# A change to a kernel

A Trainium2 kernel in raw Bass for eight cores. Each change is traced through the code before it is run; then its result is given, and at the end why.

## The inputs

The reference program's inputs, by name, type and shape, before any split over the cores:

~~~text
x: float32 [32, 64, 128]
ctx_1024: float32 [32, 1601, 128]
L0_xattn_Wq: float32 [128, 128]
L0_xattn_bq: float32 [128]
L0_xattn_Wk: float32 [128, 128]
L0_xattn_bk: float32 [128]
L0_xattn_Wv: float32 [128, 128]
L0_xattn_bv: float32 [128]
L0_xattn_Wo: float32 [128, 128]
L0_attn_w_qkv: float32 [128, 384]
L0_attn_b_qkv: float32 [384]
L0_attn_a_q: float32 [8, 16]
L0_attn_b_q: float32 [16, 8]
L0_attn_a_v: float32 [8, 16]
L0_attn_b_v: float32 [16, 8]
L0_attn_w_proj: float32 [128, 128]
L0_attn_b_proj: float32 [128]
L0_ffn_gate_w: float32 [8, 128]
L0_ffn_w1: float32 [8, 512, 128]
L0_ffn_w2: float32 [8, 128, 512]
L0_ffn_w3: float32 [8, 512, 128]
~~~

## The kernel

This version passes the check below. Parts that the changes do not touch are left out, as marked.

~~~python
from contextlib import ExitStack
import concourse.bass as bass
from concourse import mybir
import numpy as np
F32 = mybir.dt.float32
BF16 = mybir.dt.bfloat16
U32 = mybir.dt.uint32
I32 = mybir.dt.int32
ALU = mybir.AluOpType
ACT = mybir.ActivationFunctionType
AX = mybir.AxisListType
CORES = 8
B_ALL, N, C = 32, 64, 128
B = B_ALL // CORES
M = 1601
H, D = 16, 8
T = B * N
TILES = T // 128
PAIRS = H // 2
GROUPS = 2
GP = PAIRS // GROUPS
MT = -(-M // 128)
MPAD = MT * 128
# ... lines 24 to 27 left out
SLOT_STEP = 8
CELL = 64
MAX_ROWS = [6, 7, 14]
CUTS = [(0, 402), (402, 400), (802, 400), (1202, 399)]
NCUT = len(CUTS)
UC = GP * NCUT
# ... lines 34 to 61 stand in the diff
HT = HID // 128
EPS = 1e-5
ROOT_BITS = float(0x5f3759df)
ROOT_STEPS = 3
ROOT_OPS = 2 + 3 * ROOT_STEPS - 1
SCALE = float(D) ** -0.5
# ... lines 68 to 75 stand in the diff
STAGES = ["turn", "q", "k", "v", "s0", "s1", "w0", "w1", "values", "project", "turn again", "gate"]
STAGE = {name: n for n, name in enumerate(STAGES)}
A_FROM = GROUPS * (B // TILES) + 1
# ... lines 79 to 91 left out
BASE = [("WqT0", 128), ("WkT0", 128), ("bq0", 1), ("bk0", 1), ("block_heads", 2)]
# ... lines 93 to 97 left out
    return sum(w for _, w in pack)
def column(pack, name):
    at = 0
# ... lines 101 to 104 left out
INS = {
    "x": (T, C), "ctxT": (B, C, M), "first": (128, width(FIRST)), "base": (128, width(BASE)),
    "cross": (128, width(CROSS)),
    "self": (128, width(SELF)), "lora": (R, width(LORAS)),
    "W1T": (C, EXPERTS, HID), "W3T": (C, EXPERTS, HID), "W2T": (128, EXPERTS, HT, C),
}
def neighbour(b, g, k):
# ... lines 112 to 121 stand in the diff
    u = GROUPS * b + g
    chunks = [(u + 1, n) for n in range(ahead(u + 1), UC)] + [(u + 2, n) for n in range(ahead(u + 2))]
# ... lines 124 to 130 stand in the diff
        for g in range(GROUPS):
            order += [c for c in s1_chunks(b, g) if c]
    return order
S1_NUMBER = {c: n for n, c in enumerate(s1_order())}
def s1_bank(n):
    banks = FIRST_BANKS if n < UC else S1_BANKS
    return banks[n % len(banks)]
def s1_before(n):
    return max((i + 1 for i in range(n) if s1_bank(i) == s1_bank(n)), default=0)
def values_at():
    at, kept = {}, []
    for pair in range(MT * GROUPS * B // 2):
# ... lines 143 to 149 left out
def uses():
    out = [("m", 0, 0)]
    for b in range(B):
        for g in range(GROUPS):
            for s in range(MT):
                if (c := k_at(b, g, s)) is not None:
                    out.append(("k", b + 2, c))
                if g == 1 and s in V_AT and b + 1 < B:
# ... lines 158 to 164 stand in the diff
                out += [("a", 0, STAGE[n]) for n in SHARED if STAGE_AT[n] == MT * (GROUPS * b + g - A_FROM) + s]
# ... lines 166 to 175 stand in the diff
        return where.enter_context(nc.sbuf_tensor(name, shape, dt))
    def sem(name):
        return ctx.enter_context(nc.semaphore(name))
    def wait(eng, s, v):
        if v > 0:
            eng.wait_ge(s, v)
    def unit(b, g):
        return GROUPS * b + g
    def there(b, g=0):
        return 0 <= b < B
# ... lines 186 to 188 left out
        for name, at in STAGE_AT.items():
# ... lines 190 to 200 left out
    with ctx:
        x_all = sb("x_all", [128, TILES, C])
        first = sb("first_sb", [128, width(FIRST)])
        base = sb("base_sb", [128, width(BASE)])
# ... lines 205 to 209 left out
        def of_first(n):
            return first[:, column(FIRST, n)]
# ... lines 212 to 217 left out
        def of_base(n):
            return base[:, column(BASE, n)]
# ... lines 220 to 233 left out
        xnT = sb("xnT", [128, T])
        bo = sb("bo", [128, C])
        mxc = sb("mxc", [128, 2, GP, NCUT])
# ... lines 237 to 242 left out
        lwq = sb("lwq", [128, HG, BLOCKS, 32])
# ... lines 244 to 249 left out
        V2 = sb("V2", [128, B, PAIRS, 32])
# ... lines 251 to 264 left out
        Kpart = sb("Kpart", [128, 2, 3, M], BF16, where=early)
        Krest = sb("Krest", [128, NCUT, CUTS[0][1]], where=early)
        Qst = sb("Qst", [128, PAIRS, T], BF16, where=early)
        Kst = sb("Kst", [128, 2, PAIRS, MPAD], BF16, where=early)
        V = sb("V", [128, 2, MT, PAIRS, 32], where=early)
# ... lines 270 to 284 left out
        ps = ctx.enter_context(nc.psum_tensor("ps", [128, 8, 512], F32))
        psS2 = ps[:, 3:6, :]
        psO = ps[:, 6, :]
        psM = ps[:, 7, :]
        def k_bank(b, c):
            return psM if b >= 2 else ps[:, front_bank("k", b, c), :]
        def v_bank(b, c):
# ... lines 292 to 307 stand in the diff
        made = sem("made")
        warm_made = sem("warm_made")
        qst_made = sem("qst_made")
        nmp_made = sem("nmp_made")
        pads = sem("pads")
        ln_stat = sem("ln_stat")
        ln_std = sem("ln_std")
        root = sem("root")
        ln_tr = sem("ln_tr")
        ln_ev = sem("ln_ev")
        proj = sem("proj")
# ... lines 319 to 324 left out
        q0_proj = sem("q0_proj")
        q0_ev = sem("q0_ev")
        kmid_done = sem("kmid_done")
        kf_done = sem("kf_done")
        khi1_done = sem("khi1_done")
# ... lines 330 to 332 left out
        krest2_done = sem("krest2_done")
        kmid2_done = sem("kmid2_done")
        klo_done = sem("klo_done")
        bank_full = sem("bank_full")
        v_done = sem("v_done")
        s1_done = sem("s1_done")
        max_done = sem("max_done")
# ... lines 340 to 391 left out
        def inverse_deviations(eng, n):
            k = (n - 1) // 2
            y, x, t = (a[:, k:k + 1] for a in (rstd, var_eps, newton))
            done = ROOT_OPS * (n - 1)
            for step in range(ROOT_STEPS):
                eng.wait_ge(root, done + 3 * step + 2)
                eng.tensor_scalar(t, y, y, x, ALU.mult, ALU.mult).then_inc(root, 1)
                eng.wait_ge(root, done + 3 * step + 3)
                eng.tensor_scalar(t, t, -0.5, 1.5, ALU.mult, ALU.add).then_inc(root, 1)
                eng.wait_ge(root, done + 3 * step + 4)
                eng.tensor_tensor(y, y, t, ALU.mult).then_inc(root if step < ROOT_STEPS - 1 else ln_stat, 1)
            eng.wait_ge(ln_stat, 4 * n + 3)
        block = ctx.enter_context(nc.Block())
        @block.sync
        def _(sp):
# ... lines 407 to 419 stand in the diff
                for s in range(SLOTS):
                    sp.dma_start(Qst[s::SLOT_STEP, :, :], qparts[:, Q_PART[s], :]).then_inc(qall_in, 16)
            def k_slots(b, g, parts=(0, 1, 2)):
                for s in range(SLOTS):
                    if K_PART[s] in parts:
                        sp.dma_start(Kst[s::SLOT_STEP, b % 2, GP * g:GP * g + GP, 0:M],
                                     Kpart[group_rows(g), b % 2, K_PART[s], :]).then_inc(kst_in[b % 2][g], 16)
            def k_stack(b):
                sp.wait_ge(klo_done, NCUT * (b + 1))
# ... lines 429 to 438 stand in the diff
            k_slots(0, 0, (2,))
# ... lines 440 to 445 stand in the diff
            sp.wait_ge(klo_done, 2 * NCUT)
            k_slots(1, 0, (2,))
            k_slots(1, 1)
            sp.dma_start(selfw[:], t["self"]).then_inc(self_in, 16)
            sp.dma_start(lora[:], t["lora"]).then_inc(self_in, 16)
            sp.wait_ge(bank_full, 1 + USE["v", 0, NV - 1])
            sp.dma_start(ctx_of[3], t["ctxT"][3]).then_inc(ctx_in[3], 16)
            k_stack(2)
            sp.wait_ge(s2_done, pairs_with(0))
            sp.dma_start(W3T[:], t["W3T"]).then_inc(ffn_in, 16)
            k_stack(3)
            sp.wait_ge(bank_full, 1 + USE["v", 2, NV - 1])
            sp.dma_start(W1T[:], t["W1T"]).then_inc(ffn_in, 16)
            sp.wait_ge(bank_full, 1 + USE["v", B - 1, NV - 1])
            for done in kst_in[0]:
                sp.wait_ge(done, 2 * 16 * SLOTS)
            sp.dma_start(W2T[:], t["W2T"]).then_inc(ffn_in, 16)
            for k in range(TILES):
                sp.wait_ge(y_done, 1 + max(j for j, (e, tiles) in enumerate(JOBS) if k in tiles))
                sp.dma_start(out[128 * k:128 * k + 128], x_all[:, k, :]).then_inc(o_out, 16)
            sp.wait_ge(o_out, 16 * TILES)
        @block.gpsimd
# ... lines 468 to 491 stand in the diff
            def k_high(b, c):
                at, w = CUTS[c]
                n = NCUT * (b - 2) + c
                if c == 0:
                    for done in kst_in[b % 2]:
                        pool.wait_ge(done, 16 * SLOTS)
                pool.wait_ge(kf_done, NCUT * (b - 1) + c + 1)
                high, rest = Kpart[:, b % 2, 0, at:at + w], rest_of(b, c)
                nc.gpsimd.tensor_copy(high, rest).then_inc(khi2_done, 1)
# ... lines 501 to 506 stand in the diff
                pool.wait_ge(den_done, 3 * u + 3)
                nc.gpsimd.tensor_tensor(On[:, g, :], O[:, g, :], den[:, g, :], ALU.mult).then_inc(norm_done, 1)
                pool.wait_ge(norm_done, u + 1)
# ... lines 510 to 520 left out
            def k_rest(b, c):
                at, w = CUTS[c]
                pool.wait_ge(khi1_done, NCUT * b + c + 1)
                rest = rest_of(b, c)
# ... lines 525 to 530 stand in the diff
            k_rest(1, 0)
            for c in range(1, NCUT):
# ... lines 533 to 539 stand in the diff
                p = P2[:, n % 2, :].rearrange("p (a k) -> p a k", k=N)
                nc.gpsimd.tensor_tensor(p, p, den2[:, n % 2, :].unsqueeze(2).broadcast_to((128, 8, N)), ALU.mult)\
                  .then_inc(c_norm, 1)
# ... lines 543 to 553 stand in the diff
                if b == B - 1:
                    for n in range(2):
                        weights(n)
                divide(b, 0)
            divide(B - 1, 1)
# ... lines 559 to 563 left out
        def _(pe):
            mm = nc.tensor.matmul
            def turn_tiles(n, bank):
                pe.wait_ge(ln_stat, 4 * n + 4)
                for k in norm_tiles(n):
                    at = 128 * (k - norm_tiles(n)[0])
                    last = nc.tensor.transpose(bank[:, at:at + 128], xn[:, k, :], ident)
                last.then_inc(ln_tr, 1)
            def bank(kind, b, c):
# ... lines 573 to 579 left out
                if last == "l":
                    read, count = ((lora_ev, 1), (wq2_done, 1), (lora_ev, 7), (lora_ev, 8))[cc]
                    pe.wait_ge(read, count)
# ... lines 583 to 586 left out
            def bank_in_front(kind, b, c):
                before = IN_RING.index((kind, b, c)) - 4
                if before >= 0:
                    last, bb, cc = IN_RING[before]
                    pe.wait_ge({("k", 0): krest0_done, ("k0", 0): k0_done, ("k", 1): kf_done}[last, bb], cc + 1)
# ... lines 592 to 599 stand in the diff
                at, w = CUTS[c]
                if b >= 2:
                    bank("k", b, c)
                else:
                    bank_in_front("k", b, c)
                if b and c == 0:
                    pe.wait_ge(ctx_in[b], 16)
                if b == 0 and c % HC == 0:
                    pe.wait_ge(ctx0_in[c // HC], 16)
                mm(k_bank(b, c)[:, 0:w], of_first("WkT"), ctx_of[b][:, at:at + w], start=True, stop=True)\
                    .then_inc(bank_full, 1)
            def v_chunk(b, c):
                if b:
                    bank("v", b, c)
                    pe.wait_ge(ctx_in[b], 16)
                else:
                    bank_in_front("v", 0, c)
                    if c == 0:
                        pe.wait_ge(cross_in, 16)
                for m in range(VT * c, min(VT * c + VT, MT)):
                    w = 128 if m < MT - 1 else LAST_ROWS
                    last = mm(v_bank(b, c)[0:w, 128 * (m - VT * c):128 * (m - VT * c) + 128],
                              ctx_of[b][:, 128 * m:128 * m + w], of_cross("WvT"), start=True, stop=True)
                last.then_inc(bank_full, 1)
            def first_s1(c):
                at, w = CUTS[c]
                for j in range(GP):
                    number = S1_NUMBER[0, 0, GP * c + j]
                    if j == 0:
                        pe.wait_ge(k0_done, c + 1)
                    if number == 0:
                        pe.wait_ge(q0_done, 1)
                    if number == FIRST_BANKS.index(7):
                        pe.wait_ge(proj_ev, 1)
                    wait(pe, max_done, s1_before(number))
                    block = slice(32 * j, 32 * j + 32)
                    mm(ps[:, s1_bank(number), 0:w], Q0[block, :], K0[block, at:at + w], start=True, stop=True)\
                        .then_inc(s1_done, 1)
            def s1(b, g, n):
                j, c = chunk_of(n)
                at, w = CUTS[c]
# ... lines 641 to 654 stand in the diff
                pe.wait_ge(nm_chain, 5 * unit(b, g) + 5)
                for j in range(GP):
                    swapped = j % 2 if b or g else 0
                    for h in range(2):
                        of = CELL * (h ^ swapped)
                        last = mm(psM[CELL * h:CELL * h + CELL, N * j:N * j + N], nmp[:, g, j, :], identb[:, of:of + CELL],
                                  start=True, stop=True)
# ... lines 662 to 675 stand in the diff
                                rows, at = CELL * h, GP * N * half + N * j
                                last = mm(psS2[k:k + KEYS, (2 * pair + h) % S2_BANKS, at:at + N],
                                          Kst[rows:rows + CELL, b % 2, GP * g + j, 128 * m + k:128 * m + k + KEYS],
                                          Qst[rows:rows + CELL, GP * g + j, N * b:N * b + N], start=True, stop=True)
                last.then_inc(s2_done, 1)
            def av(n):
                b, g, m = tile_of(n)
                if m == 0:
                    pe.wait_ge(v_done, NV * (b + 1))
                    pe.wait_ge(pads, FILLS.index(("V0", "V1")[b % 2]) + 1)
                    wait(pe, o_read, unit(b, g))
# ... lines 687 to 693 left out
            def project_out(b):
                bank("y", b, 0)
                pe.wait_ge(norm_done, unit(b, 1) + 1)
                r = N * (b % 2)
                for g in range(GROUPS):
                    for h in range(2):
                        last = mm(psM[r:r + N, 0:C], On[:, g, N * h:N * h + N], WoP[:, g, h, :],
                                  start=(g == 0 and h == 0), stop=(g == 1 and h == 1))
                last.then_inc(bank_full, 1)
            pe.wait_ge(warm_made, 1)
            for n in range(WARM):
# ... lines 705 to 731 stand in the diff
                    mm(psM[:, 0:128], of_cross("bv"), of_cross("WoT"), start=True, stop=True)
                    pe.wait_ge(self_in, 16 * 2)
                    mm(psM[:, 128:256], of_lora("aqT"), of_lora("bbq"), start=True, stop=True)
                    last = mm(psM[:, 256:384], of_lora("avT"), of_lora("bbv"), start=True, stop=True)
                if part == 1:
                    pe.wait_ge(lora_ev, 4)
                    last = mm(psM, of_self("wqT"), lwq[:].rearrange("p a b c -> p (a b c)"), start=True, stop=True)
# ... lines 739 to 744 left out
                if part == 3:
                    pe.wait_ge(lora_ev, 7)
                    last = mm(psM[:, 0:128], bv2[:], of_self("Wp"), start=True, stop=True)
                last.then_inc(bank_full, 1)
            def step(b, g):
                nxt = neighbour(b, g, 1)
                todo = s1_chunks(b, g)
                for m in range(MT):
# ... lines 753 to 762 stand in the diff
                    if g == 1 and m in V_AT and b + 1 < B:
                        v_chunk(b + 1, V_AT[m])
                    for tile in AV_AT.get(n, ()):
# ... lines 766 to 772 stand in the diff
                    if name := stage_at(late(b, g, m)):
                        stage(0, name)
            def stage(k, name):
                if k == 0 and name in SHARED:
                    bank("a", 0, STAGE[name])
                elif k == 0:
                    before = [n for n in STAGES[:STAGE[name]] if OWN_BANK.get(n) == OWN_BANK[name]]
                    pe.wait_ge(*(a_read(0, before[-1]) if before else (max_done, len(S1_NUMBER))))
                elif STAGE[name] < 2:
                    pe.wait_ge(max_done, len(S1_NUMBER))
                    pe.wait_ge(x1_done, B)
                else:
                    pe.wait_ge(*a_read(k, STAGES[STAGE[name] - 2]))
                to = a_bank(k, name)
# ... lines 787 to 789 left out
                elif name in ("q", "k"):
                    pe.wait_ge(ln_ev, 2 * k + 2)
                    w, done = (Wq2[:], q2_pe) if name == "q" else (of_self("wk"), k2_pe)
# ... lines 793 to 795 left out
                    last.then_inc(done, 1)
                elif name == "v":
                    pe.wait_ge(ln_ev, 2 * k + 2)
# ... lines 799 to 919 left out
        def _(act):
# ... lines 921 to 926 left out
            def evacuate(n, bank):
                act.wait_ge(ln_tr, n + 1)
                nc.scalar.activation(xnT[:, norm_columns(n)], bank[:, 0:128 * len(norm_tiles(n))], ACT.Copy)\
                  .then_inc(ln_ev, 1)
            def first_k_in(c):
                at, w = CUTS[c]
                act.wait_ge(bank_full, USE["k0", 0, c] + 1)
                nc.scalar.activation(K0[:, at:at + w], ps[:, front_bank("k0", 0, c), 0:w], ACT.Identity,
                                     bias=of_base("bk0")).then_inc(k0_done, 1)
            def k_in(b, c):
                at, w = CUTS[c]
                act.wait_ge(bank_full, USE["k", b, c] + 1)
                if b == 0:
                    nc.scalar.activation(Kpart[:, 0, 0, at:at + w], k_bank(0, c)[:, 0:w], ACT.Identity, bias=of_first("bk"))\
                      .then_inc(khi1_done, 1)
                    return
                if b > 1:
                    act.wait_ge(klo_done, NCUT * (b - 1) + c + 1)
                nc.scalar.activation(rest_of(b, c), k_bank(b, c)[:, 0:w], ACT.Identity, bias=of_first("bk"))\
                  .then_inc(kf_done, 1)
            def k_high(c):
                at, w = CUTS[c]
                act.wait_ge(kf_done, c + 1)
                nc.scalar.activation(Kpart[:, 1, 0, at:at + w], rest_of(1, c), ACT.Copy).then_inc(khi1_done, 1)
            def k_middle(b, c):
                at, w = CUTS[c]
                act.wait_ge(krest1_done if b else krest0_done, c + 1)
                nc.scalar.activation(Kpart[:, b, 1, at:at + w], rest_of(b, c), ACT.Copy).then_inc(kmid_done, 1)
            def v_in(b, c):
                n = min(VT, MT - VT * c)
                w = 128 if c < NV - 1 else LAST_ROWS
                act.wait_ge(bank_full, USE["v", b, c] + 1)
                if b >= 2 and c == 0:
                    act.wait_ge(av_done, MT * unit(b - 1, 0))
                nc.scalar.activation(V[0:w, b % 2, VT * c:VT * c + n, :, 0:16],
                                     v_bank(b, c)[0:w, 0:128 * n].rearrange("p (m a k) -> p m a k", a=PAIRS, k=16),
                                     ACT.Copy).then_inc(v_done, 1)
            def exp(n):
                act.wait_ge(s2_done, n // 2 + 1)
                wait(act, av_done, n // 2 * 2 + 2 - P_SLOTS)
                nc.scalar.activation(P[:, n % P_SLOTS, :], psS2[:, n % S2_BANKS, :], ACT.Exp).then_inc(exp_done, 1)
            def read_out(b, g):
                u = unit(b, g)
                act.wait_ge(av_done, MT * u + MT)
                wait(act, norm_done, u - 1)
                nc.scalar.activation(O[:, g, :], psO[:, 0:128], ACT.Copy).then_inc(o_read, 1)
            act.wait_ge(made, 1)
# ... lines 974 to 994 stand in the diff
                    last = nc.scalar.activation(K2[:, a, :], a_bank(k, "k")[:, 128 * a:128 * a + 128], ACT.Identity,
                                                bias=of_self("sbk")[:, a:a + 1])
                last.then_inc(k2_done, 1)
            def read(k, name):
                bank = a_bank(k, name)
# ... lines 1000 to 1009 left out
                elif name in ("w0", "w1") and k:
                    half = int(name == "w1")
                    act.wait_ge(c_tr, 2 * k + half + 1)
                    nc.scalar.activation(P2T[:, half, :], bank, ACT.Copy).then_inc(c_trv, 1)
# ... lines 1014 to 1022 left out
            for b in range(B):
                for g in range(GROUPS):
                    for m in range(MT):
                        prev, nxt = neighbour(b, g, -1), neighbour(b, g, 1)
# ... lines 1027 to 1046 left out
            def gate(n):
                act.wait_ge(h_pe, 2 * n + 1)
                wait(act, h_done, n - 1)
                nc.scalar.activation(sil[:, n % 2, :], ps[:, 1 + n % 2, :], ACT.Tanh, scale=0.5).then_inc(h_sil, 1)
# ... lines 1051 to 1077 left out
        @block.vector
        def _(dve):
            v = nc.vector
# ... lines 1081 to 1087 stand in the diff
                    dve.wait_ge(*((x1_done, 2 * k + 2) if n % 2 else (x2_done, k + 1)))
                for m in norm_tiles(n):
                    last = v.bn_stats(stats[:, m, :], x_all[:, m, :])
                last.then_inc(ln_stat, 1)
                dve.wait_ge(ln_stat, 4 * n + 1)
                for m in norm_tiles(n):
                    last = v.bn_aggr(mv[:, m, :], stats[:, m, :])
                last.then_inc(ln_stat, 1)
                if n:
                    y, x = rstd[:, k:k + 1], var_eps[:, k:k + 1]
                    done = ROOT_OPS * (n - 1)
                    dve.wait_ge(ln_stat, 4 * n + 2)
                    v.tensor_scalar(x, mv[:, k, 1:2], EPS, None, ALU.add).then_inc(root, 1)
                    dve.wait_ge(root, done + 1)
                    v.tensor_scalar(y.bitcast(I32), x.bitcast(I32), -0.5, ROOT_BITS, ALU.mult, ALU.add).then_inc(root, 1)
            def norm_rows(n):
                if n == 0:
                    dve.wait_ge(ln_std, 1)
                    v.reciprocal(rstd[:], std[:]).then_inc(ln_stat, 1)
                dve.wait_ge(ln_stat, 4 * n + 3)
# ... lines 1108 to 1110 left out
                last.then_inc(ln_stat, 1)
# ... lines 1112 to 1115 left out
            def queries():
                dve.wait_ge(proj, 1)
                v.tensor_scalar(qf[:], psM[:, 0:T], of_first("bq"), SCALE, ALU.add, ALU.mult).then_inc(proj_ev, 1)
            def first_queries():
                dve.wait_ge(q0_proj, 1)
                v.tensor_scalar(q0f, ps[:, 0, T:T + N], of_base("bq0"), SCALE, ALU.add, ALU.mult).then_inc(q0_ev, 1)
                dve.wait_ge(q0_ev, 1)
                v.tensor_tensor(Q0.rearrange("p (h q) -> p h q", h=2), q0f.unsqueeze(1).broadcast_to((128, 2, N)),
                                of_base("block_heads").unsqueeze(2).broadcast_to((128, 2, N)), ALU.mult).then_inc(q0_done, 1)
            def k_rest(c):
                at, w = CUTS[c]
# ... lines 1127 to 1136 stand in the diff
                q = Qst[:, GP * g:GP * g + GP, N * b:N * b + N]
                v.tensor_tensor(q, psM[:, 0:GP * N].rearrange("p (j q) -> p j q", j=GP), q, ALU.add).then_inc(max_rows, 1)
            def chunk_max(b, g, n):
                j, c = chunk_of(n)
                number = S1_NUMBER[b, g, n]
# ... lines 1142 to 1147 stand in the diff
                v.tensor_reduce(nmf[:, g, :], mxc[:, g, :, :], AX.X, ALU.max, negate=True).then_inc(nm_chain, 1)
                dve.wait_ge(nm_chain, 5 * u + 1)
                dve.wait_ge(nmp_made, 1)
                v.tensor_copy(nmp[:, g, :, MAX_ROWS[0]], nmf[:, g, :]).then_inc(nm_chain, 1)
                dve.wait_ge(nm_chain, 5 * u + 2)
                v.tensor_tensor(nmf[:, g, :], nmf[:, g, :], nmp[:, g, :, MAX_ROWS[0]], ALU.subtract).then_inc(nm_chain, 1)
                dve.wait_ge(nm_chain, 5 * u + 3)
                v.tensor_copy(nmp[:, g, :, MAX_ROWS[1]], nmf[:, g, :]).then_inc(nm_chain, 1)
                dve.wait_ge(nm_chain, 5 * u + 4)
                v.tensor_tensor(nmp[:, g, :, MAX_ROWS[2]], nmf[:, g, :], nmp[:, g, :, MAX_ROWS[1]], ALU.subtract).then_inc(nm_chain, 1)
            def sums_up(b, g, half):
# ... lines 1159 to 1163 left out
                columns = den[:, g, N * half:N * half + N]
                v.reciprocal(columns, columns).then_inc(den_done, 1)
            def residual(b):
                dve.wait_ge(bank_full, USE["y", b, 0] + 1)
                dve.wait_ge(bo_done, 2)
# ... lines 1169 to 1182 stand in the diff
                dve.wait_ge(bank_full, USE["l", 0, part] + 1)
                if part == 0:
                    v.tensor_copy(bo[:], psM[:, 0:128]).then_inc(bo_done, 1)
                    v.tensor_tensor(lw[:], psM[:, 128:384].rearrange("p (a c) -> p a c", a=2),
# ... lines 1187 to 1195 left out
                    dve.wait_ge(pads, len(FILLS))
                    v.tensor_copy(lwq[:, :, :, 0:D], lw[:, 0, :].rearrange("p (i a d) -> p a i d", i=BLOCKS, d=D))\
                     .then_inc(lora_ev, 1)
                if part == 2:
                    v.tensor_copy(Wv2[:].rearrange("p h (a d) -> p h a d", d=D),
                                  psM[:, 0:128].rearrange("p (a h d) -> p h a d", h=2, d=D)).then_inc(lora_ev, 1)
                    v.tensor_copy(bv2[:], psM[:, 128:256]).then_inc(lora_ev, 1)
                    v.tensor_scalar(SBQ2[:], psM[:, 256:256 + 2 * HG].rearrange("p (a k) -> p a k", k=2)[:, :, 0], SCALE,
                                    None, ALU.mult).then_inc(lora_ev, 1)
                if part == 3:
                    v.tensor_tensor(bo2[:], psM[:, 0:C], of_self("bp"), ALU.add).then_inc(lora_ev, 1)
            def add_bias(k):
                dve.wait_ge(ln_stat, 4 * (2 * k + 1) + 4)
                v.tensor_tensor(x_all[:, k, :], x_all[:, k, :], bo2[:], ALU.add).then_inc(bo_done, 1)
            def read(k, name):
                bank = a_bank(k, name)
# ... lines 1212 to 1216 left out
                elif name in ("s0", "s1"):
# ... lines 1218 to 1224 left out
                    v.tensor_tensor(P2[:, half, :].rearrange("p (a k) -> p a k", k=N), scores,
                                    nm2[:, half, :].unsqueeze(2).broadcast_to((128, 8, N)), ALU.add).then_inc(c_sub, 1)
                elif name in ("w0", "w1") and k == 0:
                    half = int(name == "w1")
                    dve.wait_ge(c_tr, half + 1)
                    v.tensor_copy(P2T[:, half, :], bank).then_inc(c_trv, 1)
                elif name == "turn again" and k == 0:
                    dve.wait_ge(ln_tr, 3)
                    v.tensor_copy(xnT[:, 0:128], bank[:, 0:128]).then_inc(ln_ev, 1)
                elif name == "values" and k == 0:
                    dve.wait_ge(c_av, 1)
                    v.tensor_copy(O2[:].rearrange("p g q -> p (g q)"), bank[:, 0:GROUPS * 128]).then_inc(c_o, 1)
                elif name == "project":
                    dve.wait_ge(c_y, k + 1)
                    dve.wait_ge(bo_done, 3 + k)
                    v.tensor_tensor(x_all[:, k, :], bank[:, 0:C], x_all[:, k, :], ALU.add).then_inc(x2_done, 1)
            def sums(n):
                dve.wait_ge(c_exp, n + 1)
                wait(dve, c_norm, n - 1)
# ... lines 1244 to 1247 left out
            def step(b, g):
                prev, nxt = neighbour(b, g, -1), neighbour(b, g, 1)
                todo = s1_chunks(b, g)
                for m in range(MT):
# ... lines 1252 to 1254 left out
                    for _ in range(s1_at(b, g)[m]):
                        if chunk := todo.pop(0):
                            chunk_max(*chunk)
                            if chunk[2] == UC - 1:
# ... lines 1259 to 1269 stand in the diff
                    for n, at in NORM_AT.items():
                        if at[0] == tile:
                            statistics(n)
# ... lines 1273 to 1281 left out
            def best_two(k):
                done = 10 * k
                dve.wait_ge(g_pe, k + 1)
                v.tensor_copy(gs[:, k, :], a_bank(k, "gate")[:, 0:EXPERTS]).then_inc(g_chain, 1)
                dve.wait_ge(g_chain, done + 1)
                v.max(top[:, k, :], gs[:, k, :]).then_inc(g_chain, 1)
                dve.wait_ge(g_chain, done + 2)
                v.max_index(topi[:, k, :], top[:, k, :], gs[:, k, :]).then_inc(g_chain, 1)
                dve.wait_ge(g_chain, done + 3)
                v.tensor_copy(topf[:, k, :], topi[:, k, :])
                v.tensor_tensor(tw[:, 0, k:k + 1], top[:, k, 1:2], top[:, k, 0:1], ALU.subtract).then_inc(g_chain, 1)
            def combine(k):
                done = 10 * k
                dve.wait_ge(g_exp, k + 1)
                v.tensor_scalar(tw[:, 2, k:k + 1], tw[:, 1, k:k + 1], 1.0, None, ALU.add).then_inc(g_chain, 1)
                dve.wait_ge(g_chain, done + 5)
                v.reciprocal(tw[:, 2, k:k + 1], tw[:, 2, k:k + 1]).then_inc(g_chain, 1)
                dve.wait_ge(g_chain, done + 6)
                v.tensor_tensor(tw[:, 3, k:k + 1], tw[:, 1, k:k + 1], tw[:, 2, k:k + 1], ALU.mult).then_inc(g_chain, 1)
                dve.wait_ge(g_chain, done + 7)
# ... lines 1302 to 1376 left out
def kernel(**inputs):
# ... lines 1378 to 1380 left out
    xa, at, ff = "L0_xattn_", "L0_attn_", "L0_ffn_"
    f = np.float32
    rows = np.arange(128)
# ... lines 1384 to 1401 left out
    parts = {
# ... lines 1403 to 1414 left out
        "gateT": a[ff + "gate_w"].T, "iota": np.tile(np.arange(EXPERTS, dtype=f), (128, 1)),
# ... lines 1416 to 1437 left out
~~~

## The check

Each version is built for the chip and then run in the instruction-level simulator with its race detector on. The run must end, and the outputs must be finite and agree with the reference within bounds. A version can fail by a data race, a semaphore race, a deadlock, NaN or inf, wrong values, a read of memory that it has not written, or a refusal by the build. The simulator fills memory that was never written with NaN and refuses most reads of bytes that still belong to an earlier tile.

## Change 1, to the kernel above

~~~diff
--- before.py
+++ after.py
@@ -34,28 +34,26 @@
 HALVES = 2
 HC = NCUT // HALVES
 HALF = [(CUTS[HC * h][0], sum(w for _, w in CUTS[HC * h:HC * h + HC])) for h in range(HALVES)]
-S1_AT = [[2, 0, 2, 0, 2, 0, 2, 0, 2, 0, 2, 0, 4], [0, 4, 0, 2, 0, 2, 0, 2, 0, 2, 0, 4, 0]]
-S1_AT_FIRST = [[4, 0, 2, 0, 4, 0, 4, 0, 2, 0, 0, 0, 0], [0, 4, 0, 4, 0, 4, 0, 4, 0, 2, 0, 2, 0],
-               [4, 0, 2, 0, 4, 0, 2, 0, 2, 0, 2, 0, 4]]
-S1_AHEAD = {1: 0, 2: 0, 3: 4}
-M_AT = 9
-M_AT_FIRST = 11
+S1_AT = [[0, 0, 4, 0, 4, 0, 4, 0, 4, 0, 0, 0, 0], [0, 3, 0, 3, 0, 3, 0, 4, 0, 3, 0, 2, 0],
+         [3, 0, 3, 0, 3, 0, 3, 0, 2, 0, 2, 0, 2], [0, 3, 0, 3, 0, 3, 0, 3, 0, 3, 0, 3, 0],
+         [3, 0, 3, 0, 2, 0, 2, 0, 3, 0, 2, 0, 3], [0, 3, 0, 3, 0, 2, 0, 3, 0, 2, 0, 3, 0],
+         [3, 0, 2, 0, 2, 0, 2, 0, 2, 0, 2, 0, 3], [0] * MT]
+S1_AHEAD = {1: 0, 2: 0, 3: 2, 4: 4, 5: 6}
+M_AT = [10, 12, 10, 11, 9, 9, 9]
 K_AT = {(0, 0): 0, (0, 3): 1, (0, 6): 2, (1, 0): 3}
-KMID_AT = {(0, 3): 0, (0, 6): 1, (0, 9): 2, (1, 3): 3}
-K_AT_FIRST = {(0, 3): 0, (0, 6): 1, (0, 9): 2, (1, 0): 3}
-KMID_AT_FIRST = {(0, 6): 0, (0, 9): 1, (0, 12): 2, (1, 3): 3}
-K1_MID_AT = {1: 2, 2: 3}
+K_AT_FIRST = {(0, 5): 0, (0, 7): 1, (0, 9): 2, (1, 0): 3}
+K1_MID_AT = {0: 0, 1: 1, 2: 2, 3: 3}
 V_AT = {1: 0, 3: 1, 5: 2, 7: 3}
-L_AT = {(0, 1, 10): 0, (1, 1, 10): 1, (1, 1, 12): 2, (2, 0, 2): 3}
-SUMS_AT = {6: 0, 8: 1}
+L_AT = {(0, 1, 10): 0, (1, 1, 12): 1, (2, 0, 2): 2, (2, 0, 4): 3}
+SUMS_AT = {5: 0, 6: 1}
 S2_BANKS = 3
-FIRST_BANKS = [0, 1, 2, 7]
+FIRST_BANKS = [0, 1, 6, 7]
 S1_BANKS = [0, 1, 2]
 AV_LAG = 2
 P_SLOTS = 8
 READ_OUT_AT = [3, 4]
 KEYS = 64
-Y_AT = 11
+Y_AT = [None, 9, 11, 11]
 VT = 4
 NV = -(-MT // VT)
 EXPERTS, HID = 8, 512
@@ -68,8 +66,8 @@
 LORA = 2.0
 R = 16
 BLOCKS = 4
-FILLS = ["pad", "V0", "V1", "lwq", "V2"]
-WARM = 40
+FILLS = ["V0", "V1", "lwq", "V2"]
+WARM = 64
 ONES_TWICE = 1.0019378662109375
 HG = H // BLOCKS
 SUM_ROWS = [16 + n % 16 for n in range(32)]
@@ -112,10 +110,8 @@
     return divmod(GROUPS * b + g + k, GROUPS)
 def k_at(b, g, m):
     return (K_AT if b else K_AT_FIRST).get((g, m)) if b + 2 < B else None
-def k_middle_at(b, g, m):
-    return (KMID_AT if b else KMID_AT_FIRST).get((g, m)) if b + 2 < B else None
 def m_at(b, g):
-    return M_AT if b or g else M_AT_FIRST
+    return M_AT[GROUPS * b + g] if GROUPS * b + g < len(M_AT) else None
 def ahead(u):
     return S1_AHEAD.get(u, UC // 2)
 def s1_chunks(b, g):
@@ -124,7 +120,7 @@
     return [(*divmod(v, GROUPS), n) if v < GROUPS * B else None for v, n in chunks]
 def s1_at(b, g):
     u = GROUPS * b + g
-    return S1_AT_FIRST[u] if u < len(S1_AT_FIRST) else S1_AT[g]
+    return S1_AT[u]
 def s1_order():
     order = [(0, 0, n) for n in range(UC)]
     for b in range(B):
@@ -158,7 +154,7 @@
                     out.append(("v", b + 1, V_AT[s]))
                 if s == m_at(b, g) and (g == 0 or b + 1 < B):
                     out.append(("m", b + g, 1 - g))
-                if g == 0 and s == Y_AT and b:
+                if g == 0 and s == Y_AT[b]:
                     out.append(("y", b - 1, 0))
                 if (b, g, s) in L_AT:
                     out.append(("l", 0, L_AT[b, g, s]))
@@ -166,10 +162,11 @@
     out.append(("y", B - 1, 0))
     return out
 ORDER = uses()
-IN_RING = [(kind, b, c) for kind, b in (("k", 0), ("k0", 0), ("k", 1), ("v", 0)) for c in range(NCUT)]
-USE = {u: n for n, u in enumerate(IN_RING + [u for u in ORDER if u[0] != "a" and u not in IN_RING])}
+IN_RING = [("k0", 0, 0), ("k", 0, 0), ("k", 0, 1), ("k0", 0, 1), ("k", 0, 2), ("k", 0, 3), ("k0", 0, 2), ("k0", 0, 3)]
+IN_RING += [("k", 1, c) for c in range(NCUT)] + [("v", 0, c) for c in range(NV)]
+USE = {u: n for n, u in enumerate(IN_RING[:-1] + [("m", 0, 0), IN_RING[-1]] + [u for u in ORDER[1:] if u[0] != "a"])}
 def front_bank(kind, b, c):
-    return 3 + IN_RING.index((kind, b, c)) % 4
+    return 2 + IN_RING.index((kind, b, c)) % 4
 def perceiver(nc, t, out):
     ctx = ExitStack()
     def sb(name, shape, dt=F32, where=ctx):
@@ -292,16 +289,16 @@
             return psM if b else ps[:, front_bank("v", b, c), :]
         def rest_of(b, c):
             return (Krest if b else Krest0)[:, c, 0:CUTS[c][1]]
-        def ones_of(g):
-            return Kst[:, 0, GP * g:GP * g + GP, :].rearrange("p j m -> p (j m)").bitcast(F32)
+        def ones_of(n, g):
+            return Kst[:, n, GP * g:GP * g + GP, :].rearrange("p j m -> p (j m)").bitcast(F32)
         x_in = sem("x_in")
         first_in = sem("first_in")
         base_in = sem("base_in")
         cross_in = sem("cross_in")
         self_in = sem("self_in")
         ffn_in = sem("ffn_in")
-        ones_in = sem("ones_in")
-        ones_made = [sem(f"ones_made{g}") for g in range(GROUPS)]
+        ones_made = sem("ones_made")
+        ones_made2 = sem("ones_made2")
         ident_made = sem("ident_made")
         ctx0_in = [sem(f"ctx0_in{h}") for h in range(HALVES)]
         ctx_in = [sem(f"ctx_in{n}") for n in range(B)]
@@ -407,13 +404,10 @@
             sp.dma_start(x_all[:], t["x"].rearrange("(n p) c -> p n c", p=128)).then_inc(x_in, 16)
             for h, (at, w) in enumerate(HALF):
                 sp.dma_start(ctx_of[0][:, at:at + w], t["ctxT"][0, :, at:at + w]).then_inc(ctx0_in[h], 16)
-            sp.dma_start(base[:], t["base"]).then_inc(base_in, 16)
+                if h == 0:
+                    sp.dma_start(base[:], t["base"]).then_inc(base_in, 16)
             sp.dma_start(ctx_of[1], t["ctxT"][1]).then_inc(ctx_in[1], 16)
             sp.dma_start(cross[:], t["cross"]).then_inc(cross_in, 16)
-            for done in ones_made:
-                sp.wait_ge(done, 1)
-            for row in MAX_ROWS[:2]:
-                sp.dma_start(Kst[row::SLOT_STEP, 1, :, :], Kst[row::SLOT_STEP, 0, :, :]).then_inc(ones_in, 16)
             def group_rows(g):
                 return slice(C // GROUPS * g, C // GROUPS * (g + 1))
             def q_slots():
@@ -429,10 +423,12 @@
                 for g in range(GROUPS):
                     sp.wait_ge(s2_done, pairs_with(unit(b - 2, g)))
                     k_slots(b, g)
-            sp.wait_ge(khi1_done, NCUT)
-            k_slots(0, 0, (0,))
             sp.wait_ge(split, 4)
             q_slots()
+            sp.wait_ge(khi1_done, NCUT)
+            sp.wait_ge(ones_made, 1)
+            sp.wait_ge(ones_made2, 1)
+            k_slots(0, 0, (0,))
             sp.wait_ge(kmid_done, NCUT)
             k_slots(0, 0, (1,))
             sp.wait_ge(klo_done, NCUT)
@@ -440,6 +436,7 @@
             k_slots(0, 1)
             sp.dma_start(ctx_of[2], t["ctxT"][2]).then_inc(ctx_in[2], 16)
             sp.wait_ge(khi1_done, 2 * NCUT)
+            sp.wait_ge(ones_made2, 1 + GROUPS)
             k_slots(1, 0, (0,))
             sp.wait_ge(kmid_done, 2 * NCUT)
             k_slots(1, 0, (1,))
@@ -468,24 +465,28 @@
         def _(pool):
             def fill(name):
                 rows, value = {
-                    "pad": (Kst[:, 1, :, M:MPAD], 1.0), "V0": (V[:, 0, :, :, 16:32], 1.0), "V1": (V[:, 1, :, :, 16:32], 1.0),
+                    "V0": (V[:, 0, :, :, 16:32], 1.0), "V1": (V[:, 1, :, :, 16:32], 1.0),
                     "lwq": (lwq[:].rearrange("p a b c -> p (a b c)"), 0.0),
                     "V2": (V2[:].rearrange("p a b c -> p (a b c)"), 0.0),
                 }[name]
                 nc.gpsimd.memset(rows, value).then_inc(pads, 1)
                 pool.wait_ge(pads, FILLS.index(name) + 1)
-            fill("pad")
-            nc.gpsimd.memset(ones_of(1), ONES_TWICE).then_inc(ones_made[1], 1)
-            pool.wait_ge(ones_made[1], 1)
-            nc.gpsimd.memset(Qst[:].rearrange("p j t -> p (j t)").bitcast(F32), 0.0).then_inc(qst_made, 1)
-            pool.wait_ge(qst_made, 1)
+            def ones(n, g, count):
+                nc.gpsimd.memset(ones_of(n, g), ONES_TWICE).then_inc(ones_made2, 1)
+                pool.wait_ge(ones_made2, count)
+            ones(0, 1, 1)
             pool.wait_ge(first_in, 16)
             nc.gpsimd.tensor_copy(identb[:], ident).then_inc(ident_made, 1)
             pool.wait_ge(ident_made, 1)
+            nc.gpsimd.memset(Qst[:].rearrange("p j t -> p (j t)").bitcast(F32), 0.0).then_inc(qst_made, 1)
+            pool.wait_ge(qst_made, 1)
+            pool.wait_ge(ln_stat, 4)
+            ones(1, 0, 2)
             def k_low(b, c):
                 at, w = CUTS[c]
                 n = NCUT * b + c
-                pool.wait_ge(*((kmid_done, n + 1) if b < 2 else (kmid2_done, n + 1 - 2 * NCUT)))
+                if b < 2:
+                    pool.wait_ge(kmid_done, n + 1)
                 nc.gpsimd.tensor_tensor(Kpart[:, b % 2, 2, at:at + w], rest_of(b, c),
                                         Kpart[:, b % 2, 1, at:at + w], ALU.subtract).then_inc(klo_done, 1)
                 pool.wait_ge(klo_done, n + 1)
@@ -501,6 +502,8 @@
                 pool.wait_ge(khi2_done, n + 1)
                 nc.gpsimd.tensor_tensor(rest, rest, high, ALU.subtract).then_inc(krest2_done, 1)
                 pool.wait_ge(krest2_done, n + 1)
+                nc.gpsimd.tensor_copy(Kpart[:, b % 2, 1, at:at + w], rest).then_inc(kmid2_done, 1)
+                pool.wait_ge(kmid2_done, n + 1)
             def divide(b, g):
                 u = unit(b, g)
                 wait(pool, x1_done, b)
@@ -525,6 +528,7 @@
                 nc.gpsimd.tensor_tensor(rest, rest, Kpart[:, b, 0, at:at + w], ALU.subtract).then_inc(krest1_done, 1)
                 pool.wait_ge(krest1_done, c + 1)
             query_parts()
+            ones(1, 1, 3)
             for c in range(NCUT):
                 k_low(0, c)
             fill("V0")
@@ -533,7 +537,7 @@
                 k_rest(1, c)
                 k_low(1, c - 1)
             k_low(1, NCUT - 1)
-            for name in FILLS[2:]:
+            for name in FILLS[1:]:
                 fill(name)
             def weights(n):
                 pool.wait_ge(c_sum, 2 * n + 2)
@@ -543,11 +547,10 @@
                 pool.wait_ge(c_norm, n + 1)
             for b in range(B):
                 for c in range(NCUT):
+                    if c == HC and b:
+                        divide(b - 1, 1)
                     if b + 2 < B:
                         k_high(b + 2, c)
-                    if c == HC - 1 and b:
-                        divide(b - 1, 1)
-                    if b + 2 < B:
                         k_low(b + 2, c)
                 if b == B // TILES:
                     inverse_deviations(pool, 1)
@@ -592,8 +595,8 @@
             def first_k_chunk(c):
                 at, w = CUTS[c]
                 bank_in_front("k0", 0, c)
-                if c == 0:
-                    pe.wait_ge(base_in, 16)
+                if c % HC == 0:
+                    pe.wait_ge(ctx0_in[c // HC], 16)
                 mm(ps[:, front_bank("k0", 0, c), 0:w], of_base("WkT0"), ctx_of[0][:, at:at + w],
                    start=True, stop=True).then_inc(bank_full, 1)
             def k_chunk(b, c):
@@ -641,14 +644,13 @@
                 number = S1_NUMBER[b, g, n]
                 if n == 0:
                     pe.wait_ge(kst_in[b % 2][g], 16 * SLOTS * (b // 2 + 1))
-                wait(pe, max_done, s1_before(number + 1))
-                for k in range(2):
-                    pair = GP * g + j + k
-                    for h in range(2):
-                        rows, to = CELL * h, CELL * (h ^ k)
-                        last = mm(ps[to:to + CELL, s1_bank(number + k), 0:w], Qst[rows:rows + CELL, pair, N * b:N * b + N],
-                                  Kst[rows:rows + CELL, b % 2, pair, at:at + w], start=True, stop=True)
-                    last.then_inc(s1_done, 1)
+                wait(pe, max_done, s1_before(number))
+                pair = GP * g + j
+                for h in range(2):
+                    rows, to = CELL * h, CELL * (h ^ j % 2)
+                    last = mm(ps[to:to + CELL, s1_bank(number), 0:w], Qst[rows:rows + CELL, pair, N * b:N * b + N],
+                              Kst[rows:rows + CELL, b % 2, pair, at:at + w], start=True, stop=True)
+                last.then_inc(s1_done, 1)
             def max_to_rows(b, g):
                 if b or g:
                     bank("m", b, g)
@@ -662,14 +664,14 @@
                 last.then_inc(bank_full, 1)
             def s2(pair):
                 wait(pe, exp_done, 2 * pair - 1)
+                if pair < 2:
+                    pe.wait_ge(v_done, NV - 1 + pair)
                 for half in range(2):
                     b, g, m = tile_of(2 * pair + half)
                     if m == 0:
                         pe.wait_ge(max_rows, unit(b, g) + 1)
                         if b == 0:
                             pe.wait_ge(kst_in[0][g], 16 * SLOTS)
-                        if unit(b, g) == 0:
-                            pe.wait_ge(v_done, NV)
                     for j in range(GP):
                         for k in range(0, 128, KEYS):
                             for h in range(2):
@@ -705,27 +707,32 @@
                 mm(ps[:, 2, 0:128], warm[:], warm[:], start=True, stop=True)
             pe.wait_ge(first_in, 16)
             turn_tiles(0, ps[:, 0, :])
+            pe.wait_ge(ln_ev, 1)
+            pe.wait_ge(base_in, 16)
+            mm(ps[:, 0, T:T + N], of_base("WqT0"), xnT[:, 0:N], start=True, stop=True).then_inc(q0_proj, 1)
+            mm(psM[:, 0:T], of_first("WqT"), xnT[:], start=True, stop=True).then_inc(proj, 1)
+            first_k_chunk(0)
             k_chunk(0, 0)
             k_chunk(0, 1)
-            pe.wait_ge(ln_ev, 1)
-            mm(psM[:, 0:T], of_first("WqT"), xnT[:], start=True, stop=True).then_inc(proj, 1)
-            pe.wait_ge(base_in, 16)
-            mm(ps[:, 0, T:T + N], of_base("WqT0"), xnT[:, 0:N], start=True, stop=True).then_inc(q0_proj, 1)
+            first_s1(0)
+            first_k_chunk(1)
             k_chunk(0, 2)
             k_chunk(0, 3)
-            first_k_chunk(0)
-            for c in range(1, NCUT):
-                first_k_chunk(c)
-                first_s1(c - 1)
-            first_s1(NCUT - 1)
-            for c in range(NCUT):
-                k_chunk(1, c)
-            for c in range(NV):
+            first_s1(1)
+            first_k_chunk(2)
+            first_k_chunk(3)
+            first_s1(2)
+            k_chunk(1, 0)
+            k_chunk(1, 1)
+            first_s1(3)
+            k_chunk(1, 2)
+            k_chunk(1, 3)
+            for c in range(NV - 1):
                 v_chunk(0, c)
             pe.wait_ge(ident_made, 1)
             max_to_rows(0, 0)
+            v_chunk(0, NV - 1)
             pe.wait_ge(qall_in, 16 * SLOTS)
-            pe.wait_ge(ones_in, 16 * 2)
             def into_projections(part):
                 bank("l", 0, part)
                 if part == 0:
@@ -753,10 +760,8 @@
                     n = MT * unit(b, g) + m
                     if n % 2 == 0:
                         s2(n // 2)
-                    for _ in range(s1_at(b, g)[m] // 2):
-                        chunk = todo[0]
-                        todo = todo[2:]
-                        if chunk:
+                    for _ in range(s1_at(b, g)[m]):
+                        if chunk := todo.pop(0):
                             s1(*chunk)
                     if (c := k_at(b, g, m)) is not None:
                         k_chunk(b + 2, c)
@@ -766,7 +771,7 @@
                         av(tile)
                     if m == m_at(b, g) and there(*nxt):
                         max_to_rows(*nxt)
-                    if g == 0 and m == Y_AT and b:
+                    if g == 0 and m == Y_AT[b]:
                         project_out(b - 1)
                     if (b, g, m) in L_AT:
                         into_projections(L_AT[b, g, m])
@@ -974,21 +979,28 @@
             load_table(ACT.Sqrt, 0)
             deviations()
             load_table(ACT.Exp, 1)
+            evacuate(0, ps[:, 0, :])
+            act.wait_ge(base_in, 16)
+            first_k_in(0)
             k_in(0, 0)
-            evacuate(0, ps[:, 0, :])
-            for c in range(1, NCUT):
-                k_in(0, c)
-            act.wait_ge(base_in, 16)
-            for c in range(NCUT):
+            k_in(0, 1)
+            first_k_in(1)
+            k_middle(0, 0)
+            k_in(0, 2)
+            k_in(0, 3)
+            k_middle(0, 1)
+            for c in range(HC, NCUT):
                 first_k_in(c)
                 k_middle(0, c)
-            for c in range(NCUT):
+            k_in(1, 0)
+            k_in(1, 1)
+            k_high(0)
+            k_high(1)
+            for c in range(HC, NCUT):
                 k_in(1, c)
                 k_high(c)
             for c in range(NV):
                 v_in(0, c)
-                if c < 2:
-                    k_middle(1, c)
             def keys(k, tiles):
                 act.wait_ge(k2_pe, k + 1)
                 for a in tiles:
@@ -1081,7 +1093,7 @@
             v.memset(warm[:], 0.0).then_inc(warm_made, 1)
             v.memset(eps[:], EPS).then_inc(made, 1)
             v.memset(nmp[:].rearrange("p g j k -> p (g j k)").bitcast(F32), 0.0).then_inc(nmp_made, 1)
-            v.memset(ones_of(0), ONES_TWICE).then_inc(ones_made[0], 1)
+            v.memset(ones_of(0, 0), ONES_TWICE).then_inc(ones_made, 1)
             def statistics(n):
                 if n:
                     k = (n - 1) // 2
@@ -1127,10 +1139,6 @@
                 dve.wait_ge(khi1_done, c + 1)
                 v.scalar_tensor_tensor(rest_of(0, c), k_bank(0, c)[:, 0:w], of_first("bk"), Kpart[:, 0, 0, at:at + w],
                                        ALU.add, ALU.subtract).then_inc(krest0_done, 1)
-            def k_middle(b, c):
-                at, w = CUTS[c]
-                dve.wait_ge(krest2_done, NCUT * (b - 2) + c + 1)
-                v.tensor_copy(Kpart[:, b % 2, 1, at:at + w], rest_of(b, c)).then_inc(kmid2_done, 1)
             def rows(b, g):
                 dve.wait_ge(bank_full, USE["m", b, g] + 1)
                 dve.wait_ge(qall_in, 16 * SLOTS)
@@ -1142,6 +1150,13 @@
                 dve.wait_ge(s1_done, number + 1)
                 v.tensor_reduce(mxc[:, g, j, c:c + 1], ps[:, s1_bank(number), 0:CUTS[c][1]], AX.X, ALU.max)\
                  .then_inc(max_done, 1)
+            def first_max(c):
+                for j in range(0, GP, 2):
+                    number = S1_NUMBER[0, 0, GP * c + j]
+                    bank = s1_bank(number)
+                    dve.wait_ge(s1_done, number + 2)
+                    v.tensor_reduce(mxc[:, 0, j:j + 2, c], ps[:, bank:bank + 2, 0:CUTS[c][1]], AX.X, ALU.max)\
+                     .then_inc(max_done, 2)
             def split_max(b, g):
                 u = unit(b, g)
                 dve.wait_ge(max_done, S1_NUMBER[b, g, UC - 1] + 1)
@@ -1169,14 +1184,15 @@
                 r = N * (b % 2)
                 x = x_all[r:r + N, b // 2, :]
                 v.tensor_tensor(x, psM[r:r + N, 0:C], x, ALU.add).then_inc(x1_done, 1)
+            first_queries()
+            queries()
             k_rest(0)
-            queries()
             k_rest(1)
-            first_queries()
-            for c in range(HC, NCUT):
-                k_rest(c)
-            for n in range(UC):
-                chunk_max(0, 0, n)
+            first_max(0)
+            k_rest(2)
+            k_rest(3)
+            for c in range(1, NCUT):
+                first_max(c)
             split_max(0, 0)
             rows(0, 0)
             def into_projections(part):
@@ -1259,11 +1275,9 @@
                                 split_max(*chunk[:2])
                     if m in SUMS_AT and there(*prev):
                         sums_up(*prev, SUMS_AT[m])
-                    if m == m_at(b, g) + 1 and there(*nxt):
+                    if there(*nxt) and m == min(m_at(b, g) + 1, MT - 1):
                         rows(*nxt)
-                    if (c := k_middle_at(b, g, m)) is not None:
-                        k_middle(b + 2, c)
-                    if g == 0 and m == Y_AT + 1 and b:
+                    if g == 0 and b and m == Y_AT[b] + 1:
                         residual(b - 1)
                     if L_AT.get((b, g, m), 1) != 1:
                         into_projections(L_AT[b, g, m])
~~~

### Trace

1. Inventory, in diff order.
- Schedule tables: `S1_AT` becomes eight rows. `S1_AHEAD`, `M_AT`, `K_AT_FIRST`, `K1_MID_AT`, `L_AT`, `SUMS_AT` and `Y_AT` change. `FIRST_BANKS` becomes [0, 1, 6, 7].
- `FILLS` loses "pad"; `WARM` becomes 64.
- `m_at`, `s1_at` and `uses` follow the tables. `IN_RING`, `USE` and `front_bank` are reordered, and the front banks become 2 to 5.
- `ones_of(n, g)`, `ones_made` and `ones_made2` replace the `ones_in` DMAs.
- SP: `base` moves up, `q_slots()` moves up, and waits on the ones are added.
- Pool: memsets of `Kst`, the `ln_stat` wait, the middle part of `Kpart` inside `k_high`, and the place of `divide`.
- PE: front order, `s1` one chunk at a time, `v_done` waits in `s2`, and `v_chunk(0, 3)` after `max_to_rows(0, 0)`.
- ACT: front order.
- DVE: `first_max`, front order, no `k_middle`.

2. Sizes. `PAIRS` = 8, `GP` = 4, `NCUT` = 4, `UC` = 16, `MT` = 13, and there are 8 units. Do the table sums match `s1_chunks`?
- u=0: 16+0 = 16, row sum 16. u=1: 16+2 = 18, row 18.
- u=2: 14+4 = 18, row 18. u=3: 12+6 = 18, row 18.
- u=4: 10+8 = 18, row 18. u=5: 8+8 = 16, row 16.
- u=6: 8 chunks and 8 `None`, row 16. u=7: row of zeros, so nothing is popped.
No pop runs off a list and no chunk is dropped.

3. Count of `bank_full`. PE issues k0(0), k(0,0), k(0,1), k0(1), k(0,2), k(0,3), k0(2), k0(3), k(1,0..3), v(0,0..2), m(0,0), v(0,3). `USE` is `IN_RING[:-1] + [("m", 0, 0), IN_RING[-1]]`, which is the same sequence. `max_to_rows(0, 0)` is number 15, and `rows` waits for 16. The counts agree.

4. Front ring reuse. `bank_in_front` waits on the entry four back: k(0,2) on k0_done 1, k(0,3) on krest0_done 1, k0(2) on krest0_done 2, k0(3) on k0_done 2, k(1,0) on krest0_done 3, k(1,1) on krest0_done 4, k(1,2) and k(1,3) on k0_done 3 and 4, v on kf_done 1 to 4. For a k(0,c) bank the last reader is DVE's `k_rest`, which itself waits `khi1_done`, so both readers are covered.

5. Banks 0, 1, 6, 7 in the front.
- Bank 0 holds the transposes. PE waits `ln_ev` 1 before the q0 product at columns 256:320, and number 0 waits `q0_done`.
- Bank 7 holds the projection. `FIRST_BANKS.index(7)` is 3, and number 3 waits `proj_ev` 1.
- Numbers 4 to 7 wait max_done 1 to 4; number 15 waits 12.
`first_max` has j = 0 and 2: `s1_bank(4c)` = 0 and `s1_bank(4c+2)` = 6, so `bank:bank + 2` is 0-1 or 6-7. It waits `number + 2` and adds 2. Its output `mxc[:, 0, j:j + 2, c]` is [128, 2] from [128, 2, w]. The Trainium skill (Advanced Engine Details) says one instruction may read several PSUM banks. After c=3 `max_done` is 16, as `split_max` requires. Whether an increment of 2 on a compute instruction is accepted is not stated as a prohibition for the hardware; a small doubt stays.

6. Does the front deadlock? DVE runs first_queries, queries, k_rest 0 and 1, first_max(0), k_rest 2 and 3, first_max 1 to 3.
- k_rest(1) needs k_in(0,1), whose product is issued before first_s1(0).
- first_max(0) needs first_s1(0), which needs k0_done 1, q0_done and proj_ev, all earlier.
- k_rest(3) needs k(0,3), issued before first_s1(1), which needs krest0_done 1. ACT's k_middle(0,0) needs the same.
- first_s1(2) needs max_done up to 8 from first_max(1), after k_rest(3). ACT's first_k_in(2) and (3) read products issued before first_s1(2).
- first_s1(3) needs max_done 12. k_in(1,0) and k_in(1,1) do not depend on it.
No cycle.

7. Hand-over to the main loop. `s2(0)` writes banks 3 and 4 and waits v_done 3; v(0,1) and v(0,2) sit in 3 and 4. `s2(1)` writes banks 5 and 3 and waits v_done 4; v(0,3) sits in 5. Number 16 takes bank 1 and waits 14. Number 17 takes bank 2 and has no `max_done` predecessor. Is its last reader covered? v(0,0) is the last there, and s2(0) at m=0 already waited v_done 3, while s1 starts at m=2. Bank 6 becomes `psO`: `av` follows `s2(0)`, which waited `max_rows` 1, after all 16 maxima. Closed.

8. New `s1`. `CELL * (h ^ j % 2)` parses as h ^ (j % 2), the swap that `max_to_rows` undoes with `swapped = j % 2`. The wait is now per chunk, for that chunk's own bank. kst_in is waited at n == 0.

9. Ones. `Kst` parts are written by DVE (0,0) and Pool (0,1), (1,0), (1,1). SP waits `ones_made` 1 and `ones_made2` 1 before any slot of buffer 0, and `1 + GROUPS` = 3 before buffer 1; PE waits the slot DMAs. The pad columns M:MPAD are inside the full memsets. So removing `ones_in` and "pad" leaves no unwritten row. `pads` counts come from `FILLS.index` or `len(FILLS)` in the printed uses.

10. Pool. `k_high` now writes the middle part with kmid2_done n+1 and waits on it, so `k_low` for b >= 2 is ordered. The overwrite of `Kpart` is guarded by both `kst_in` at c == 0. In the front, `k_rest(1, c)` precedes `k_low(1, c-1)`, which needs kmid_done from ACT's k_middle(1, c-1). With `K1_MID_AT` in order 0 to 3, k_middle(1,1) needs k_rest(1,1), issued before that k_low. ACT's call site is left out; no cycle shows from the printed waits. `divide(0, 1)` follows k_low(3,1), whose product is at u=2, m=3, while y(0) is at m=9.

11. psM order and late rows. u=2: y at 9, residual at 10, m at 10, rows at 11; the DVE order matches. u=1: l0 at 10, m at 12, rows at min(13, 12) = 12. Is that late for s2? u=1 ends at tile 25, and the pair (24, 25) stays inside the unit, so unit 2 is first needed at tile 26. Even units end on a pair reaching into the next; their m is at 10, 10, 9, 9, with rows by 11. u=3: m at 11, rows and l1 at 12. Then l2 at (2,0,2) and l3 at (2,0,4) match lora_ev 7 and 8. For u=7 `m_at` is None, and DVE tests `there(*nxt)` before adding 1. `Y_AT[0]` is None but guarded by `b` where DVE adds 1.

12. Early slots of the next batches. Unit 4, n=0 falls at u=2, m=10, and waits the second round of kst_in[0][0]. k_stack(2) needs klo_done 12, fed by k(2,3) at u=1, m=0, and s2 of units 0 and 1. Both are earlier.

13. Views. `K0`, `Q0` and `q0f` are defined in left-out lines. ACT may now write `Krest` and `Kpart[:, 1, 0]` for c 0 and 1 before first_s1(3) reads `K0`. An overlap would be a race, but the printed lines show none, so this stays only a doubt.

14. Weighing. No fault follows from the printed lines. The riskiest new access is the s1 write into bank 2 with no `max_done` wait; `pe.wait_ge(v_done, NV - 1 + pair)` closes it. Remaining doubts are the storage of `K0`, the increment of 2, and left-out ACT call sites. The forecast is that the version passes.

Verdict before the run: it passes the check (chance of passing: 80 in 100).

### Result

The version passed the check. It also gave the right result on a Trainium2 chip.

## Why change 1 passed

A near version failed with a data race:

~~~text
PsumBankConflict: PSUM bank conflict (core 0): Activation READ(ps) and the earlier PE WRITE(ps) both use PSUM bank 0, partitions 0-31, and nothing orders them: the earlier instruction is PE instruction #68 and engine Activation is only synchronized with PE instructions through #66.
Prior Instruction I-461 :  PE Matmult out=[dt.float32@ps_set+128:[[4096, 128], [1, 128]]] in=[dt.float32@first_sb_set:[[386, 128], [1, 128]], dt.float32@xn_set+128:[[256, 128], [1, 128]]] start_tensor_calc=True stop_tensor_calc=True is_transpose=True tile_size=(128, 128) tile_position=(0, 0)  update:S[ln_tr]++1
[cut]
~~~

From that version to this one:

~~~diff
--- before.py
+++ after.py
@@ -35,10 +35,10 @@
 HC = NCUT // HALVES
 HALF = [(CUTS[HC * h][0], sum(w for _, w in CUTS[HC * h:HC * h + HC])) for h in range(HALVES)]
-S1_AT = [[0, 0, 3, 0, 3, 0, 3, 0, 3, 0, 4, 0, 0], [0, 3, 0, 3, 0, 3, 0, 4, 0, 3, 0, 2, 0],
+S1_AT = [[0, 0, 4, 0, 4, 0, 4, 0, 4, 0, 0, 0, 0], [0, 3, 0, 3, 0, 3, 0, 4, 0, 3, 0, 2, 0],
          [3, 0, 3, 0, 3, 0, 3, 0, 2, 0, 2, 0, 2], [0, 3, 0, 3, 0, 3, 0, 3, 0, 3, 0, 3, 0],
          [3, 0, 3, 0, 2, 0, 2, 0, 3, 0, 2, 0, 3], [0, 3, 0, 3, 0, 2, 0, 3, 0, 2, 0, 3, 0],
          [3, 0, 2, 0, 2, 0, 2, 0, 2, 0, 2, 0, 3], [0] * MT]
 S1_AHEAD = {1: 0, 2: 0, 3: 2, 4: 4, 5: 6}
-M_AT = [11, 12, 11, 10, 9, 9, 9]
+M_AT = [10, 12, 10, 11, 9, 9, 9]
 K_AT = {(0, 0): 0, (0, 3): 1, (0, 6): 2, (1, 0): 3}
 K_AT_FIRST = {(0, 5): 0, (0, 7): 1, (0, 9): 2, (1, 0): 3}
@@ -707,5 +707,4 @@
                 mm(ps[:, 2, 0:128], warm[:], warm[:], start=True, stop=True)
             pe.wait_ge(first_in, 16)
-            turn_tiles(0, ps[:, 0, :])
             turn_tiles(0, ps[:, 0, :])
             pe.wait_ge(ln_ev, 1)
~~~

The easiest place to break was PSUM bank 0 at the start of the front. `turn_tiles(0, ps[:, 0, :])` writes two transposes there, and only the last raises `ln_tr`. ACT's `evacuate(0, ps[:, 0, :])` waits `ln_tr` for 1 and reads the bank. PE then holds at `pe.wait_ge(ln_ev, 1)` before it writes the `of_base("WqT0")` product into columns `T:T + N` of the same bank. So one side is always finished before the other starts.

The near version had the `turn_tiles` line twice, both ahead of the `ln_ev` wait. Its first pass already satisfied ACT's wait, and nothing held the second pass. The message fits: PE #68 is a transpose to `ps_set+128` with `update:S[ln_tr]++1`, while Activation is ordered only through #66, the last transpose of the first pass. The deleted line is what differs there; the changed `S1_AT` and `M_AT` entries, those of unit 0 included, are used only in the main loop, after the front.

The rule is stated by the message, and the Trainium skill's PSUM page agrees: two engines on one bank and quadrant need an order, whatever the addresses. The second pass writes the same values, so what the message reports is the missing order. The page adds that a colliding read can return wrong data. The extra pass also raises `ln_tr` once more, so later waits on it, such as `dve.wait_ge(ln_tr, 3)`, would be met one pass early. The near version on a chip: not run.

The trace in hindsight. The forecast was right. Step 5 decided it for bank 0: "PE waits `ln_ev` 1 before the q0 product". It left out the other half, ACT's wait for `ln_tr` 1, which is enough only because the transposes are issued once; the final step ranked bank 2 as the riskiest access instead. The result settles the open doubts of steps 5, 10 and 13 for this kernel: the increment of 2 in `first_max`, the left-out ACT calls of `k_middle(1, c)`, and the storage of `K0`. Steps 10 and 13 rested on left-out lines.

To carry over. When a front sequence that shares one PSUM bank between PE and ACT is reordered, count how many writes come before the reader's wait value is reached and how many can come after it, before the next PE wait on that reader.
